# A change to a kernel

A Trainium2 kernel in raw Bass. Each change is traced through the code before it is run; then its result is given, and at the end why.

## The inputs

From the reference program:

~~~python
kernel_name = 'mk_dlrm_tower_d1_rec_r8_26dc84'
~~~

The reference program's inputs, by name, type and shape:

~~~text
dense_ctx: float32 [512, 16]
ids: int32 [512, 26]
tbl_0: float32 [125000, 32]
tbl_1: float32 [1250, 32]
tbl_2: float32 [12500, 32]
tbl_3: float32 [125000, 32]
tbl_4: float32 [125000, 32]
tbl_5: float32 [12500, 32]
tbl_6: float32 [12500, 32]
tbl_7: float32 [125000, 32]
tbl_8: float32 [12500, 32]
tbl_9: float32 [125000, 32]
tbl_10: float32 [12500, 32]
tbl_11: float32 [125000, 32]
tbl_12: float32 [125000, 32]
tbl_13: float32 [1250, 32]
tbl_14: float32 [1000, 32]
tbl_15: float32 [1250, 32]
tbl_16: float32 [12500, 32]
tbl_17: float32 [12500, 32]
tbl_18: float32 [1250, 32]
tbl_19: float32 [1250, 32]
tbl_20: float32 [1000, 32]
tbl_21: float32 [1000, 32]
tbl_22: float32 [1000, 32]
tbl_23: float32 [1250, 32]
tbl_24: float32 [1250, 32]
tbl_25: float32 [1250, 32]
W_top1: float32 [272, 512]
b_top1: float32 [512]
W_top2: float32 [512, 256]
b_top2: float32 [256]
W_top3: float32 [256, 1]
L0_rec_W1: float32 [128, 26, 26]
L0_rec_b1: float32 [128]
L0_rec_W2: float32 [128, 128, 26]
L0_rec_b2: float32 [128]
~~~

## The kernel

This version passes the check below.

~~~python
import concourse.bass as bass
from concourse import mybir
from contextlib import ExitStack
B, F, K, H = 512, 26, 32, 128
P = 128
TILES = B // P
Q = P // K
CH = P // Q
NA, NB = 14, 12
HA, HB = NA // 2, NB // 2
ONE = F
NF = F + 1
WA, WB = 3, 2
SA, SB = WA + 1, WB + 1
QA, QB = HA * SA, HB * SB + HB // 2
IA, IB = 2 * QA, 2 * QB
PA = IA + HA * HA
PBO = IB + 1 + HB * HB
RB = PBO + NB
CROSS = PA + PBO
PAIRS = CROSS + NB * NA
PK = 64
XA, XB = HA + WA, HB + WB
EB = 2 * XA
EW = EB + 2 * XB
COL_ONE, COL_B = NA, NA + 1
GB = NB // 2
D_IN, M1, M2 = 16, 512, 256
EG = 4
NE = CH // EG
PARTS = ((0, 8), (8, 24))
L1_AT = 2
BANK = 512
def pair_columns():
    half_a = [(x, (x + s - WA) % HA) for s in range(SA) for x in range(HA)]
    half_b = [(x, (x + s) % HB) for s in range(SB) for x in range(HB)] + [(x, x + SB) for x in range(HB // 2)]
    shifted = lambda pairs, f: [(x + f, y + f) for x, y in pairs]
    across = lambda f, n: [(f + x, f + n + y) for x in range(n) for y in range(n)]
    a = half_a + shifted(half_a, HA) + across(0, HA)
    b = shifted(half_b, NA) + shifted(half_b, NA + HB) + [(ONE, ONE)] + across(NA, HB)
    return a + b + [(a, NA + b) for b in range(NB) for a in range(NA)]
def build(nc, ids, tables, w1_xy, w1_yx, w2, b2, dense, wt1, bt1, wt2, bt2, wt3, ident_in, out):
    fp32, i32 = mybir.dt.float32, mybir.dt.int32
    ALU, ACT = mybir.AluOpType, mybir.ActivationFunctionType
    ctx = ExitStack()
    with ctx:
        def sb(name, shape, dt=fp32):
            return ctx.enter_context(nc.sbuf_tensor(name, shape, dt))
        def sem(name):
            return ctx.enter_context(nc.semaphore(name))
        idx = sb("idx", [P, TILES, F], i32)
        rows = sb("rows", [P, F, K])
        ex = sb("ex", [P, CH, EW])
        bd = sb("bd", [P, CH, Q, NF])
        prod = sb("prod", [P, CH, PA + RB])
        TA = sb("TA", [PA, 1 + NB, P])
        TB = sb("TB", [RB, NA + 1, P])
        PTA = sb("PTA", [PK + IA, HA, P])
        PTB = sb("PTB", [PK + IB + 1, HB, P])
        gram = sb("gram", [GB * NA, 2, P])
        w1a = sb("w1a", [H, PAIRS])
        w1b = sb("w1b", [H, PAIRS])
        w1s = sb("w1s", [H, PAIRS])
        w2s = sb("w2s", [H, F, H])
        Fw = sb("Fw", [H, F, CROSS])
        Fa = sb("Fa", [H, 2 * XA, NB, 2 * XA])
        Fb = sb("Fb", [H, 2 * XB, 2 * XB, NA])
        Fa1 = sb("Fa1", [H, XA, XA, HA])
        Fa2 = sb("Fa2", [H, XA, HA, XA])
        Fb1 = sb("Fb1", [H, XB, XB, HB])
        Fb2 = sb("Fb2", [H, XB, HB, XB])
        wA = sb("wA", [PA, NB, H])
        wB = sb("wB", [PBO, NA, H])
        wPA = sb("wPA", [PK + IA, HA, H])
        wPB = sb("wPB", [PK + IB + 1, HB, H])
        v1 = sb("v1", [P, 4, H])
        ident = sb("identity", [P, P])
        b2s = sb("b2s", [H, 1])
        b2k = sb("b2k", [H, 1])
        den = sb("den", [D_IN, B])
        t1 = sb("t1", [P, 3, M1])
        t2 = sb("t2", [P, M1 // P, M2])
        t3 = sb("t3", [P, M2 // P])
        c1 = sb("c1", [P, M1 // P])
        c2 = sb("c2", [P, M2 // P])
        Z = sb("Z", [P, 2, P])
        hd = sb("hd", [P, M1 // P, B])
        h1 = sb("h1", [P, M1 // P, P])
        h2 = sb("h2", [P, M2 // P, P])
        Y = sb("Y", [1, B])
        scrap = sb("scrap", [1, 1])
        ps = [ctx.enter_context(nc.psum_tensor(f"ps{i}", [P, BANK], fp32)) for i in range(8)]
        psA, psB = ps[0:2], ps[2:4]
        psZ = ps[5], ps[4]
        psH1, psH2 = ps[6:8]
        psY = psH2[0:1, M2:M2 + P]
        psV = ps[3]
        ids_in, pairs_in, ident_in_sb = sem("ids_in"), sem("pairs_in"), sem("identity_in")
        W2_CUTS = ((NA, NA + 4), (NA + 4, F), (0, NA // 2), (NA // 2, NA))
        w2_in = [sem(f"w2_part{n}_in") for n in range(len(W2_CUTS))]
        top_in = sem("top_in")
        a_rows, b_rows = sem("a_rows_gathered"), sem("b_rows_gathered")
        a_taken, b_taken = sem("a_rows_transposed"), sem("b_rows_transposed")
        b2_in, b2_ready = sem("b2_in"), sem("b2_ready")
        cleared, ones_set, gap_set = sem("cleared"), sem("ones_set"), sem("gaps_set")
        w1_sum, w1_ready = sem("w1_summed"), sem("w1_ready")
        f_done = sem("f_in_psum")
        f_kept = [sem("f_in_sbuf_by_act"), sem("f_in_sbuf_by_dve")]
        tr_done = sem("transposed_in_psum")
        tr_kept = [sem("transposed_in_sbuf_by_act"), sem("transposed_in_sbuf_by_dve")]
        v_done, v_kept = sem("z1_weights_in_psum"), sem("z1_weights_in_sbuf")
        a_wrapped, b_wrapped = sem("a_fields_repeated"), sem("b_fields_repeated")
        bd_a, bd_b = sem("a_fields_in_block_diagonal"), sem("b_fields_in_block_diagonal")
        a_prods, b_prods = sem("a_products_ready"), sem("b_products_ready")
        hd_done, hd_kept, h1_sum = sem("dense_part_in_psum"), sem("dense_part_in_sbuf"), sem("h1_summed")
        a_mom_done, b_mom_done = sem("a_moments_in_psum"), sem("b_moments_in_psum")
        a_mom_kept, b_mom_kept = sem("a_moments_in_sbuf"), sem("b_moments_in_sbuf")
        a1_a2_copies, fold_copies, fold_step = sem("a1_a2_copies"), sem("fold_copies"), sem("fold_step")
        inner_folded, w_folded = sem("inner_weights_folded"), sem("mixed_weights_folded")
        gram_in = sem("gram_in")
        z_done, z_kept = sem("z_in_psum"), sem("z_in_sbuf")
        h1_done, h1_kept = sem("h1_in_psum"), sem("h1_in_sbuf")
        h2_done, h2_kept = sem("h2_in_psum"), sem("h2_in_sbuf")
        y_done, y_kept = sem("y_in_psum"), sem("y_in_sbuf")
        out_done = sem("out_written")
        by_dve = [n % 2 == 1 and n < 14 for n in range(F)]
        taken = lambda n: sum(d == by_dve[n] for d in by_dve[:n + 1])
        f_order = list(range(NA, F)) + list(range(NA))
        def in_banks(slots):
            return [slots[i:i + 4] for i in range(0, len(slots), 4)]
        early = in_banks([("PB", j) for j in range(NA, F)]) + in_banks([("PA", j) for j in range(NA)])
        late = in_banks([("A", j) for j in range(NA, F)]) + in_banks([("B", j) for j in range(NA)])
        banks = early + late
        weights_by_dve = [n >= len(early) and (n - len(early)) % 2 == 1 for n in range(len(banks))]
        weights_taken = lambda n: sum(d == weights_by_dve[n] for d in weights_by_dve[:n + 1])
        block = ctx.enter_context(nc.Block())
        def view(tensor, start, steps):
            base = tensor[:]
            return bass.AP(base.tensor, base.offset + start, [list(base.ap[0])] + ([[s, n] for s, n in steps if n > 1] or [[1, 1]]))
        def diagonal(copy, q, first, width, lo, n, col):
            part = slice(q * K, (q + 1) * K)
            src = ex[part, :, first:first + 2 * width].rearrange("p c (u f) -> p c u f", u=2)[:, :, :, lo:lo + n]
            return copy(bd[part, :, q, col:col + 2 * n].rearrange("p c (u f) -> p c u f", u=2), src)
        def take_f(copy, n):
            j, bank = f_order[n], ps[n % 8]
            copy(Fw[:, j, :], bank[:, 0:CROSS])
            if j < NA:
                mixed = bank[:, CROSS:PAIRS].rearrange("h (b u a) -> h b u a", b=NB, u=2)
                to = Fa[:, j // HA * XA + WA + j % HA].rearrange("h b (u a) -> h b u a", u=2)
                copy(to[:, :, :, 0:WA], mixed[:, :, :, HA - WA:])
                return copy(to[:, :, :, WA:], mixed)
            j -= NA
            mixed = bank[:, CROSS:PAIRS].rearrange("h (u b a) -> h u b a", u=2, a=NA)
            to = Fb[:, j // HB * XB + j % HB].rearrange("h (u b) a -> h u b a", u=2)
            copy(to[:, :, HB:, :], mixed[:, :, 0:WB, :])
            return copy(to[:, :, 0:HB, :], mixed)
        def take_moments(copy, kind, k):
            def put(dst, rows, start, n, col):
                src = (psA if kind == "A" else psB)[k % 2][0:rows, 0:EG * Q * NF]
                return copy(dst[start:start + rows].rearrange("p j (q c) -> p c q j", q=Q)[:, k * EG:(k + 1) * EG],
                            src.rearrange("p (c q j) -> p c q j", c=EG, q=Q)[:, :, :, col:col + n])
            if kind == "A":
                put(TA, PA, 0, 1 + NB, COL_ONE)
                put(PTA, IA, 0, HA, 0)
                return put(PTA, IA, PK, HA, HA)
            put(TB, RB, 0, NA + 1, 0)
            put(PTB, IB + 1, 0, HB, COL_B)
            return put(PTB, IB + 1, PK, HB, COL_B + HB)
        def take_weights(copy, n):
            src = ps[4 + n % 4][:].rearrange("p (s h) -> p s h", h=H)
            runs = []
            for s, (kind, j) in enumerate(banks[n]):
                if kind == "A":
                    place = (wA, 0, PA, j - NA)
                elif kind == "B":
                    place = (wB, 0, PBO, j)
                elif kind == "PA":
                    place = (wPA, j // HA * PK, IA, j % HA)
                else:
                    place = (wPB, (j - NA) // HB * PK, IB + 1, (j - NA) % HB)
                if runs and runs[-1][1][:3] == place[:3]:
                    runs[-1][2] += 1
                else:
                    runs.append([s, place, 1])
            for s, (dst, start, rows, at), count in runs:
                i = copy(dst[start:start + rows, at:at + count, :], src[0:rows, s:s + count, :])
            return i
        @block.sync
        def _(sp):
            sp.dma_start(idx[:], ids.rearrange("(t p) f -> p t f", p=P)).then_inc(ids_in, 16)
            for n, (lo, hi) in enumerate(W2_CUTS):
                sp.dma_start(w2s[:, lo:hi, :], w2[:, lo:hi, :]).then_inc(w2_in[n], 16)
            sp.dma_start(t1[:, 0:2, :], wt1[0:2 * P, :].rearrange("(s p) n -> p s n", p=P)).then_inc(top_in, 16)
            sp.dma_start(t1[0:D_IN, 2, :], wt1[2 * P:2 * P + D_IN, :]).then_inc(top_in, 16)
            sp.dma_start(t2[:], wt2.rearrange("(s p) n -> p s n", p=P)).then_inc(top_in, 16)
            sp.dma_start(t3[:], wt3).then_inc(top_in, 16)
            sp.dma_start(c1[:], bt1).then_inc(top_in, 16)
            sp.dma_start(c2[:], bt2).then_inc(top_in, 16)
            sp.dma_start(den[:], dense).then_inc(top_in, 16)
            with sp.Fori(NE, NE * TILES + 1, NE) as count:
                sp.wait_ge(b_mom_kept, count)
                sp.wait_ge(z_kept, count)
                for b in range(NB):
                    sp.dma_start(gram[b % GB * NA:(b % GB + 1) * NA, b // GB, :],
                                 TB[PBO + b:PBO + b + 1, 0:NA, :]).then_inc(gram_in, 16)
            sp.wait_ge(y_kept, TILES)
            sp.dma_start(out, Y[:]).then_inc(out_done, 16)
            sp.wait_ge(out_done, 16)
        @block.gpsimd
        def _(pool):
            for t in (PTA, PTB):
                nc.gpsimd.memset(t[32:PK], 0.0).then_inc(gap_set, 1)
            pool.wait_ge(ids_in, 16)
            for t in range(TILES):
                for f in range(F):
                    if t > 0 and f == 0:
                        pool.wait_ge(a_taken, t)
                    if t > 0 and f == NA:
                        pool.wait_ge(b_taken, t)
                    nc.gpsimd.indirect_dma_start(
                        rows[:, f, :], None, tables[f],
                        bass.IndirectOffsetOnAxis(ap=idx[:, t, f:f + 1], axis=0),
                    ).then_inc(a_rows if f < NA else b_rows, 16)
        @block.vector
        def _(dve):
            nc.vector.memset(bd[:], 0.0).then_inc(cleared, 1)
            dve.wait_ge(pairs_in, 32)
            nc.vector.tensor_tensor(w1s[:], w1a[:], w1b[:], ALU.add).then_inc(w1_sum, 1)
            dve.wait_ge(w1_sum, 1)
            for c, step, n in ((WA * HA, QA, HA), (PA, QB, HB), (PA + IB, 1, 1)):
                for_both = [(step, 2), (1, n)] if n > 1 else [(1, 1)]
                nc.vector.tensor_copy(view(w1s, c, for_both), view(w1a, c, for_both)).then_inc(w1_ready, 1)
            nc.vector.memset(prod[:, :, PA + IB:PA + IB + 1], 1.0).then_inc(ones_set, 1)
            dve.wait_ge(cleared, 1)
            for q in range(Q):
                nc.vector.memset(bd[q * K:(q + 1) * K, :, q, COL_ONE:COL_ONE + 1], 1.0).then_inc(ones_set, 1)
            for t in (wPA, wPB):
                nc.vector.memset(t[32:PK], 0.0).then_inc(ones_set, 1)
            for n in range(F):
                if by_dve[n]:
                    dve.wait_ge(f_done, n + 1)
                    take_f(nc.vector.tensor_copy, n).then_inc(f_kept[1], 1)
            dve.wait_ge(b2_in, 16)
            nc.vector.tensor_scalar(b2k[:], b2s[:], float(K), None, ALU.mult).then_inc(b2_ready, 1)
            def circle(c0, chunks, col, e0, wrap, shifts, n):
                return nc.vector.tensor_tensor(
                    view(prod, c0 * (PA + RB) + col, [(PA + RB, chunks), (n, shifts), (1, n)]),
                    view(ex, c0 * EW + e0, [(EW, chunks), (0, shifts), (1, n)]),
                    view(ex, c0 * EW + e0 - wrap, [(EW, chunks), (1, shifts), (1, n)]), ALU.mult)
            def across(c0, chunks, col, e0, e1, n):
                return nc.vector.tensor_tensor(
                    view(prod, c0 * (PA + RB) + col, [(PA + RB, chunks), (n, n), (1, n)]),
                    view(ex, c0 * EW + e0, [(EW, chunks), (1, n), (0, n)]),
                    view(ex, c0 * EW + e1, [(EW, chunks), (0, n), (1, n)]), ALU.mult)
            def halves(lo, hi, width):
                first = 0 if width == XA else EB
                return ex[:, :, first:first + 2 * width].rearrange("p c (u f) -> p c u f", u=2)[:, :, :, lo:hi]
            def arrive_a(t):
                dve.wait_ge(a_rows, 16 * NA * t + 16 * NA)
                for u in range(2):
                    i = nc.vector.transpose(ex[:, :, u * XA + WA:(u + 1) * XA].rearrange("p c f -> p f c"),
                                            rows[:, u * HA:(u + 1) * HA, :])
                i.then_inc(a_taken, 1)
            def part_a(t, used):
                dve.wait_ge(a_taken, t + 1)
                nc.vector.tensor_copy(halves(0, WA, XA), halves(HA, XA, XA)).then_inc(a_wrapped, 1)
                if used is not None:
                    dve.wait_ge(b_mom_done, used)
                for q in range(Q):
                    diagonal(nc.vector.tensor_copy, q, 0, XA, WA, HA, 0).then_inc(bd_a, 1)
                across(0, CH, IA, WA, XA + WA, HA)
                dve.wait_ge(a_wrapped, t + 1)
                for u in range(2):
                    i = circle(0, CH, u * QA, u * XA + WA, WA, SA, HA)
                i.then_inc(a_prods, 1)
            def part_b(t):
                dve.wait_ge(b_rows, 16 * NB * t + 16 * NB)
                for u in range(2):
                    i = nc.vector.transpose(ex[:, :, EB + u * XB:EB + u * XB + HB].rearrange("p c f -> p f c"),
                                            rows[:, NA + u * HB:NA + (u + 1) * HB, :])
                i.then_inc(b_taken, 1)
                dve.wait_ge(b_taken, t + 1)
                nc.vector.tensor_copy(halves(HB, XB, XB), halves(0, WB, XB)).then_inc(b_wrapped, 1)
                dve.wait_ge(b_wrapped, t + 1)
                for c0, chunks in PARTS:
                    c = slice(c0, c0 + chunks)
                    nc.vector.tensor_copy(prod[:, c, PA + PBO:PA + RB].rearrange("p c (u f) -> p c u f", u=2),
                                          halves(0, HB, XB)[:, c])
                    across(c0, chunks, PA + IB + 1, EB, EB + XB, HB)
                    for u in range(2):
                        e0, col = EB + u * XB, PA + u * QB
                        circle(c0, chunks, col, e0, 0, SB, HB)
                        i = nc.vector.tensor_tensor(
                            prod[:, c0:c0 + chunks, col + SB * HB:col + QB], ex[:, c0:c0 + chunks, e0:e0 + SB],
                            ex[:, c0:c0 + chunks, e0 + SB:e0 + HB], ALU.mult)
                    i.then_inc(b_prods, 1)
                dve.wait_ge(bd_a, Q * t + Q)
                dve.wait_ge(bd_b, Q * t + Q)
                dve.wait_ge(a_prods, t + 1)
                dve.wait_ge(b_prods, len(PARTS) * t + len(PARTS))
            def first_layer(t):
                dve.wait_ge(h1_done, t + 1)
                nc.vector.tensor_tensor(h1[:], psH1[:].rearrange("p (m n) -> p m n", n=P),
                                        hd[:, :, bass.ds(t * P, P)], ALU.add).then_inc(h1_sum, 1)
                dve.wait_ge(h1_sum, t + 1)
                nc.vector.tensor_scalar(h1[:], h1[:], 0.0, None, ALU.max).then_inc(h1_kept, 1)
            def add(to, steps, source, start, source_steps):
                dst = view(Fw, to, steps)
                return nc.vector.tensor_tensor(dst, dst, view(source, start, source_steps), ALU.add)
            def fold_a(base, n_j, source, start, sj, sx, sy, second):
                full = SA - second
                at, shift = (WA * sx, sy) if not second else (WA * sy, sx)
                return add(base, [(CROSS, n_j), (HA, full), (1, HA)],
                           source, start + at, [(sj, n_j), (shift, full), (sx + sy, HA)])
            def fold_b(base, n_j, source, start, sj, sx, sy, second):
                shift = sy if second else sx
                add(base + second * HB, [(CROSS, n_j), (HB, SB - second), (1, HB)],
                    source, start + second * shift, [(sj, n_j), (shift, SB - second), (sx + sy, HB)])
                return add(base + SB * HB, [(CROSS, n_j), (1, HB // 2)],
                           source, start + SB * shift, [(sj, n_j), (sx + sy, HB // 2)])
            by_half = lambda t, n: t[:].rearrange("h (u j) b a -> h u j (b a)", u=2)
            AJ, BJ = NB * 2 * XA, 2 * XB * NA
            def fold_inside_b(second):
                fold_b((NA + HB) * CROSS + PA, HB, Fb1, 0, 1, XB * HB, HB, second)
                return fold_b(NA * CROSS + PA + QB, HB, Fb2, 0, XB, HB * XB, 1, second)
            def fold_inside_a(second):
                fold_a(HA * CROSS, HA, Fa1, 0, 1, XA * HA, HA, second)
                return fold_a(QA, HA, Fa2, 0, XA, HA * XA, 1, second)
            def fold_mixed_a(second):
                for u in range(2):
                    fold_a(NA * CROSS + u * QA, NB, Fa, u * XA * (AJ + 1), 2 * XA, AJ, 1, second)
                first, other = ((1, HA), (AJ, HA)) if second else ((AJ, HA), (1, HA))
                return add(NA * CROSS + IA, [(CROSS, NB), (HA, HA), (1, HA)], Fa,
                           (XA + WA) * AJ + WA if second else WA * AJ + XA + WA, [(2 * XA, NB), first, other])
            def fold_mixed_b(second):
                for u in range(2):
                    fold_b(PA + u * QB, NA, Fb, u * XB * (BJ + NA), 1, BJ, NA, second)
                first, other = ((NA, HB), (BJ, HB)) if second else ((BJ, HB), (NA, HB))
                return add(PA + IB + 1, [(CROSS, NA), (HB, HB), (1, HB)], Fb,
                           XB * BJ if second else XB * NA, [(1, NA), first, other])
            dve.wait_ge(f_kept[0], sum(not d for d in by_dve[:NB]))
            dve.wait_ge(f_kept[1], sum(by_dve[:NB]))
            nc.vector.tensor_copy(by_half(Fb, XB)[:, :, HB:XB], by_half(Fb, XB)[:, :, 0:WB])
            b_across = Fw[:, NA:F, PA + IB + 1:CROSS]
            for u, to in enumerate((Fb1, Fb2)):
                src = b_across[:, u * HB:(u + 1) * HB].rearrange("h j (x y) -> h j x y", y=HB)
                nc.vector.tensor_copy(to[:, 0:HB, 0:HB, 0:HB], src)
                if u == 0:
                    nc.vector.tensor_copy(to[:, 0:HB, HB:XB, :], src[:, :, 0:WB, :])
                else:
                    nc.vector.tensor_copy(to[:, 0:HB, :, HB:XB], src[:, :, :, 0:WB])
                i = nc.vector.tensor_copy(to[:, HB:XB, 0:HB, 0:HB], src[:, 0:WB])
            i.then_inc(fold_copies, 1)
            dve.wait_ge(fold_copies, 1)
            fold_inside_b(0).then_inc(fold_step, 1)
            dve.wait_ge(fold_step, 1)
            fold_inside_b(1).then_inc(inner_folded, 1)
            arrive_a(0)
            part_a(0, None)
            dve.wait_ge(f_kept[0], F - sum(by_dve))
            dve.wait_ge(f_kept[1], sum(by_dve))
            nc.vector.tensor_copy(by_half(Fa, XA)[:, :, 0:WA], by_half(Fa, XA)[:, :, HA:XA]).then_inc(fold_copies, 1)
            fold_mixed_b(0)
            dve.wait_ge(a1_a2_copies, 1)
            fold_inside_a(0).then_inc(fold_step, 1)
            dve.wait_ge(fold_copies, 2)
            dve.wait_ge(fold_step, 2)
            fold_inside_a(1).then_inc(inner_folded, 1)
            fold_mixed_a(0).then_inc(fold_step, 1)
            def take_b_moments(k, count):
                dve.wait_ge(b_mom_done, count)
                take_moments(nc.vector.tensor_copy, "B", k).then_inc(b_mom_kept, 1)
            part_b(0)
            dve.wait_ge(fold_step, 3)
            for k in range(NE):
                take_b_moments(k, k + 1)
                if k == 0:
                    fold_mixed_a(1)
                if k == 1:
                    fold_mixed_b(1).then_inc(w_folded, 1)
            arrive_a(1)
            for n in range(len(banks)):
                if weights_by_dve[n]:
                    dve.wait_ge(tr_done, n + 1)
                    take_weights(nc.vector.tensor_copy, n).then_inc(tr_kept[1], 1)
            part_a(1, NE)
            part_b(1)
            for k in range(NE):
                take_b_moments(k, NE + k + 1)
                if k == L1_AT + 1:
                    first_layer(0)
            with dve.Fori(2, TILES) as t:
                arrive_a(t)
                part_a(t, NE * t)
                part_b(t)
                for k in range(NE):
                    take_b_moments(k, NE * t + (k + 1))
                    if k == L1_AT + 1:
                        first_layer(t - 1)
            first_layer(TILES - 1)
        @block.scalar
        def _(act):
            act.dma_start(w1a[:], w1_xy).then_inc(pairs_in, 16)
            act.dma_start(w1b[:], w1_yx).then_inc(pairs_in, 16)
            act.dma_start(ident[:], ident_in).then_inc(ident_in_sb, 16)
            act.dma_start(b2s[:], b2).then_inc(b2_in, 16)
            for n in range(F):
                if not by_dve[n]:
                    act.wait_ge(f_done, n + 1)
                    take_f(nc.scalar.copy, n).then_inc(f_kept[0], 1)
            act.wait_ge(f_kept[1], sum(by_dve))
            act.wait_ge(f_kept[0], F - sum(by_dve))
            for u, to in enumerate((Fa1, Fa2)):
                src = Fw[:, u * HA:(u + 1) * HA, IA:PA].rearrange("h j (x y) -> h j x y", y=HA)
                main = to[:, :, WA:, :] if u == 0 else to[:, :, :, WA:]
                nc.scalar.copy(main[:, WA:], src)
                if u == 0:
                    nc.scalar.copy(to[:, WA:, 0:WA, :], src[:, :, HA - WA:, :])
                else:
                    nc.scalar.copy(to[:, WA:, :, 0:WA], src[:, :, :, HA - WA:])
                i = nc.scalar.copy(main[:, 0:WA], src[:, HA - WA:])
            i.then_inc(a1_a2_copies, 1)
            act.wait_ge(v_done, 1)
            for s, n in enumerate((PA, PBO, GB * NA, GB * NA)):
                i = nc.scalar.copy(v1[0:n, s, :], psV[0:n, s * H:(s + 1) * H])
            i.then_inc(v_kept, 1)
            def take_a_moments(k, count):
                act.wait_ge(a_mom_done, count)
                take_moments(nc.scalar.copy, "A", k).then_inc(a_mom_kept, 1)
            def take_z(s, count):
                act.wait_ge(z_done, count)
                nc.scalar.activation(Z[:, s, :], psZ[s][:, 0:P], ACT.Identity,
                                     bias=b2k[:] if s else 0.0).then_inc(z_kept, NE // 2)
            def take_h2(t):
                act.wait_ge(h2_done, t + 1)
                for m in range(M2 // P):
                    i = nc.scalar.activation(h2[:, m, :], psH2[:, m * P:(m + 1) * P], ACT.Relu, bias=c2[:, m:m + 1])
                i.then_inc(h2_kept, 1)
            def take_y(t):
                act.wait_ge(y_done, t + 1)
                nc.scalar.copy(Y[:, bass.ds(t * P, P)], psY).then_inc(y_kept, 1)
            def take_weights_of(group):
                for n in group:
                    if not weights_by_dve[n]:
                        act.wait_ge(tr_done, n + 1)
                        take_weights(nc.scalar.copy, n).then_inc(tr_kept[0], 1)
            def diagonal_b(t):
                act.wait_ge(b_taken, t + 1)
                for q in range(Q):
                    diagonal(nc.scalar.copy, q, EB, XB, 0, HB, COL_B).then_inc(bd_b, 1)
            act.wait_ge(ones_set, 1 + Q + 2)
            take_weights_of(range(len(early)))
            act.wait_ge(top_in, 7 * 16)
            for m in range(M1 // P):
                act.wait_ge(hd_done, m + 1)
                nc.scalar.activation(hd[:, m, :], ps[4 + m][:], ACT.Identity, bias=c1[:, m:m + 1]).then_inc(hd_kept, 1)
            act.wait_ge(gap_set, 2)
            act.wait_ge(cleared, 1)
            act.wait_ge(v_kept, 1)
            nc.scalar.copy(scrap[:], v1[0:1, 0, 0:1]).then_inc(z_kept, NE)
            diagonal_b(0)
            for k in range(NE):
                take_a_moments(k, k + 1)
            take_weights_of(range(len(early), len(banks)))
            act.wait_ge(b2_ready, 1)
            take_z(1, 1)
            take_z(0, 2)
            with act.Fori(0, TILES - 1) as t:
                diagonal_b(t + 1)
                for k in range(NE):
                    take_a_moments(k, NE * t + (NE + k + 1))
                take_h2(t)
                take_z(1, 2 * t + 3)
                take_y(t)
                take_z(0, 2 * t + 4)
            take_h2(TILES - 1)
            take_y(TILES - 1)
        @block.tensor
        def _(pe):
            pe.wait_ge(w1_ready, 3)
            for n, j in enumerate(f_order):
                for m, (lo, hi) in enumerate(W2_CUTS):
                    if j == lo:
                        pe.wait_ge(w2_in[m], 16)
                if n >= 8:
                    pe.wait_ge(f_kept[by_dve[n - 8]], taken(n - 8))
                nc.tensor.matmul(ps[n % 8][:, 0:PAIRS], w2s[:, j, :], w1s[:],
                                 start=True, stop=True).then_inc(f_done, 1)
            pe.wait_ge(ident_in_sb, 16)
            pe.wait_ge(f_kept[0], F - sum(by_dve))
            pe.wait_ge(f_kept[1], sum(by_dve))
            for s, (c, n) in enumerate(((0, PA), (PA, PBO), (CROSS, GB * NA), (CROSS + GB * NA, GB * NA))):
                i = nc.tensor.transpose(psV[0:n, s * H:(s + 1) * H], w1s[:, c:c + n], ident[:])
            i.then_inc(v_done, 1)
            def moments(k, tile, reuse):
                if k == 0:
                    pe.wait_ge(bd_a, Q * tile + Q)
                    pe.wait_ge(bd_b, Q * tile + Q)
                    pe.wait_ge(a_prods, tile + 1)
                for n, (c0, _) in enumerate(PARTS):
                    if k * EG == c0:
                        pe.wait_ge(b_prods, len(PARTS) * tile + (n + 1))
                for bank, col, n, done, kept in ((psA[k % 2], 0, PA, a_mom_done, a_mom_kept),
                                                 (psB[k % 2], PA, RB, b_mom_done, b_mom_kept)):
                    if reuse is not None:
                        pe.wait_ge(kept, reuse)
                    for e in range(EG):
                        c = k * EG + e
                        i = nc.tensor.matmul(bank[0:n, e * Q * NF:(e + 1) * Q * NF], prod[:, c, col:col + n],
                                             bd[:, c, :, :], start=True, stop=True)
                    i.then_inc(done, 1)
            def z2_layer(t):
                pe.wait_ge(a_mom_kept, NE * t + NE)
                pe.wait_ge(b_mom_kept, NE * t + NE)
                pe.wait_ge(z_kept, NE * t + NE)
                terms = ([(wA[:, j, :], TA[:, 1 + j, :]) for j in range(NB)] +
                         [(wB[:, j, :], TB[0:PBO, j, :]) for j in range(NA)] +
                         [(wPA[:, j, :], PTA[:, j, :]) for j in range(HA)] +
                         [(wPB[:, j, :], PTB[:, j, :]) for j in range(HB)])
                for n, (w, x) in enumerate(terms):
                    i = nc.tensor.matmul(psZ[1][:, 0:P], w, x, start=(n == 0), stop=(n == len(terms) - 1))
                i.then_inc(z_done, 1)
            def z1_layer(t):
                nc.tensor.matmul(psZ[0][:, 0:P], v1[0:PA, 0, :], TA[:, 0, :], start=True, stop=False)
                nc.tensor.matmul(psZ[0][:, 0:P], v1[0:PBO, 1, :], TB[0:PBO, NA, :], start=False, stop=False)
                pe.wait_ge(gram_in, 16 * NB * t + 16 * NB)
                for s in range(2):
                    i = nc.tensor.matmul(psZ[0][:, 0:P], v1[0:GB * NA, 2 + s, :], gram[:, s, :],
                                         start=False, stop=(s == 1))
                i.then_inc(z_done, 1)
            def layer1(t):
                pe.wait_ge(z_kept, NE * t + 2 * NE)
                for m in range(M1 // P):
                    o, cols = psH1[:, m * P:(m + 1) * P], slice(m * P, (m + 1) * P)
                    nc.tensor.matmul(o, t1[:, 1, cols], Z[:, 1, :], start=True, stop=False)
                    i = nc.tensor.matmul(o, t1[:, 0, cols], Z[:, 0, :], start=False, stop=True)
                i.then_inc(h1_done, 1)
            def layer2(t):
                pe.wait_ge(h1_kept, t + 1)
                for m in range(M2 // P):
                    for s in range(M1 // P):
                        i = nc.tensor.matmul(psH2[:, m * P:(m + 1) * P], t2[:, s, m * P:(m + 1) * P], h1[:, s, :],
                                             start=(s == 0), stop=(s == M1 // P - 1))
                i.then_inc(h2_done, 1)
            def layer3(t):
                pe.wait_ge(h2_kept, t + 1)
                for s in range(M2 // P):
                    i = nc.tensor.matmul(psY, t3[:, s:s + 1], h2[:, s, :], start=(s == 0), stop=(s == M2 // P - 1))
                i.then_inc(y_done, 1)
            def transpose_weights(group):
                for n in group:
                    if n >= 4:
                        pe.wait_ge(tr_kept[weights_by_dve[n - 4]], weights_taken(n - 4))
                    for s, (kind, j) in enumerate(banks[n]):
                        c, m = {"A": (0, PA), "B": (PA, PBO), "PA": (0, IA), "PB": (PA, IB + 1)}[kind]
                        i = nc.tensor.transpose(ps[4 + n % 4][0:m, s * H:(s + 1) * H], Fw[:, j, c:c + m], ident[:])
                    i.then_inc(tr_done, 1)
            in_b = len(in_banks(range(NB)))
            pe.wait_ge(inner_folded, 1)
            transpose_weights(range(in_b))
            pe.wait_ge(inner_folded, 2)
            transpose_weights(range(in_b, len(early)))
            pe.wait_ge(tr_kept[0], len(early))
            pe.wait_ge(top_in, 7 * 16)
            for m in range(M1 // P):
                nc.tensor.matmul(ps[4 + m][:], t1[0:D_IN, 2, m * P:(m + 1) * P], den[:],
                                 start=True, stop=True).then_inc(hd_done, 1)
            pe.wait_ge(v_kept, 1)
            pe.wait_ge(ones_set, 1 + Q + 2)
            for k in range(NE):
                moments(k, 0, k - 1 if k >= 2 else None)
            pe.wait_ge(w_folded, 1)
            pe.wait_ge(hd_kept, M1 // P)
            transpose_weights(range(len(early), len(banks)))
            for kept, by in ((tr_kept[0], False), (tr_kept[1], True)):
                pe.wait_ge(kept, sum(d == by for d in weights_by_dve))
            z2_layer(0)
            z1_layer(0)
            with pe.Fori(0, TILES - 1) as t:
                for k in range(NE):
                    moments(k, t + 1, NE * t + (NE + max(0, k - 1)))
                    if k == L1_AT:
                        layer1(t)
                layer2(t)
                z2_layer(t + 1)
                layer3(t)
                z1_layer(t + 1)
            layer1(TILES - 1)
            layer2(TILES - 1)
            layer3(TILES - 1)
def kernel(**inputs):
    import numpy as np
    import concourse.bacc as bacc
    from concourse.bass_utils import run_bass_kernel_spmd
    a = {k: np.asarray(v) for k, v in inputs.items()}
    w1, b1 = a["L0_rec_W1"], a["L0_rec_b1"]
    padded = np.zeros((H, NF, NF), w1.dtype)
    padded[:, :F, :F] = w1
    padded[:, F, F] = b1
    x, y = np.array(pair_columns()).T
    arrays = {
        "ids": np.ascontiguousarray(a["ids"]),
        "w1_xy": np.ascontiguousarray(padded[:, x, y]),
        "w1_yx": np.ascontiguousarray(padded[:, y, x]),
        "w2": np.ascontiguousarray(a["L0_rec_W2"].transpose(1, 2, 0)),
        "b2": np.ascontiguousarray(a["L0_rec_b2"].reshape(H, 1)),
        "dense": np.ascontiguousarray(a["dense_ctx"].T),
        "wt1": np.ascontiguousarray(a["W_top1"]),
        "bt1": np.ascontiguousarray(a["b_top1"].reshape(M1 // P, P).T),
        "wt2": np.ascontiguousarray(a["W_top2"]),
        "bt2": np.ascontiguousarray(a["b_top2"].reshape(M2 // P, P).T),
        "wt3": np.ascontiguousarray(a["W_top3"].reshape(M2 // P, P).T),
        "ident": np.eye(P, dtype=np.float32),
    }
    for f in range(F):
        arrays[f"tbl_{f}"] = np.ascontiguousarray(a[f"tbl_{f}"])
    nc = bacc.Bacc("TRN2", target_bir_lowering=False, num_devices=1)
    ap = {n: nc.dram_tensor(n, v.shape, mybir.dt.from_np(v.dtype), kind="ExternalInput").ap() for n, v in arrays.items()}
    out = nc.dram_tensor("y", (1, B), mybir.dt.float32, kind="ExternalOutput").ap()
    build(nc, ap["ids"], [ap[f"tbl_{f}"] for f in range(F)], ap["w1_xy"], ap["w1_yx"], ap["w2"], ap["b2"],
          ap["dense"], ap["wt1"], ap["bt1"], ap["wt2"], ap["bt2"], ap["wt3"], ap["ident"], out)
    r = run_bass_kernel_spmd(nc, [arrays], core_ids=[0])
    return r.results[0]["y"].reshape(B, 1)
~~~

## The check

Each version is built for the chip and then run in the instruction-level simulator with its race detector on. The run must end, and the outputs must be finite and agree with the reference within bounds. A version can fail by a data race, a semaphore race, a deadlock, NaN or inf, wrong values, a read of memory that it has not written, or a refusal by the build. The simulator fills memory that was never written with NaN and refuses most reads of bytes that still belong to an earlier tile. The race detector takes semaphore waits and drains, with what follows from them, as order. Queue order serves between TensorE's matmuls and transposes, except in the row-tile case below; on another engine it does not order a compute instruction's write after an earlier compute instruction's read, whatever the distance. It also counts as data races, when nothing orders them, two engines on one PSUM bank and 32-partition quadrant, reads included; two matmuls from different row tiles of one tiling mode into one bank and quadrant; and two Pool instructions in which different Q7 cores both read or both write the same 16 partitions, the cores being counted from each operand's start partition. A wait on an engine's compute instruction covers its earlier compute instructions. Most reads of SBUF or PSUM bytes last written under another tensor's name are refused, padding included.

## Change 1, to the kernel above

~~~diff
--- before.py
+++ after.py
@@ -282,6 +282,8 @@
                 dve.wait_ge(b_taken, t + 1)
                 nc.vector.tensor_copy(halves(HB, XB, XB), halves(0, WB, XB)).then_inc(b_wrapped, 1)
                 dve.wait_ge(b_wrapped, t + 1)
+                for q in range(Q):
+                    diagonal(nc.vector.tensor_copy, q, EB, XB, 0, HB, COL_B).then_inc(bd_b, 1)
                 for c0, chunks in PARTS:
                     c = slice(c0, c0 + chunks)
                     nc.vector.tensor_copy(prod[:, c, PA + PBO:PA + RB].rearrange("p c (u f) -> p c u f", u=2),
@@ -424,6 +426,10 @@
             for s, n in enumerate((PA, PBO, GB * NA, GB * NA)):
                 i = nc.scalar.copy(v1[0:n, s, :], psV[0:n, s * H:(s + 1) * H])
             i.then_inc(v_kept, 1)
+            act.wait_ge(top_in, 7 * 16)
+            for m in range(M1 // P):
+                act.wait_ge(hd_done, m + 1)
+                nc.scalar.activation(hd[:, m, :], ps[4 + m][:], ACT.Identity, bias=c1[:, m:m + 1]).then_inc(hd_kept, 1)
             def take_a_moments(k, count):
                 act.wait_ge(a_mom_done, count)
                 take_moments(nc.scalar.copy, "A", k).then_inc(a_mom_kept, 1)
@@ -444,21 +450,12 @@
                     if not weights_by_dve[n]:
                         act.wait_ge(tr_done, n + 1)
                         take_weights(nc.scalar.copy, n).then_inc(tr_kept[0], 1)
-            def diagonal_b(t):
-                act.wait_ge(b_taken, t + 1)
-                for q in range(Q):
-                    diagonal(nc.scalar.copy, q, EB, XB, 0, HB, COL_B).then_inc(bd_b, 1)
             act.wait_ge(ones_set, 1 + Q + 2)
             take_weights_of(range(len(early)))
-            act.wait_ge(top_in, 7 * 16)
-            for m in range(M1 // P):
-                act.wait_ge(hd_done, m + 1)
-                nc.scalar.activation(hd[:, m, :], ps[4 + m][:], ACT.Identity, bias=c1[:, m:m + 1]).then_inc(hd_kept, 1)
             act.wait_ge(gap_set, 2)
             act.wait_ge(cleared, 1)
             act.wait_ge(v_kept, 1)
             nc.scalar.copy(scrap[:], v1[0:1, 0, 0:1]).then_inc(z_kept, NE)
-            diagonal_b(0)
             for k in range(NE):
                 take_a_moments(k, k + 1)
             take_weights_of(range(len(early), len(banks)))
@@ -466,7 +463,6 @@
             take_z(1, 1)
             take_z(0, 2)
             with act.Fori(0, TILES - 1) as t:
-                diagonal_b(t + 1)
                 for k in range(NE):
                     take_a_moments(k, NE * t + (NE + k + 1))
                 take_h2(t)
@@ -492,6 +488,10 @@
             for s, (c, n) in enumerate(((0, PA), (PA, PBO), (CROSS, GB * NA), (CROSS + GB * NA, GB * NA))):
                 i = nc.tensor.transpose(psV[0:n, s * H:(s + 1) * H], w1s[:, c:c + n], ident[:])
             i.then_inc(v_done, 1)
+            pe.wait_ge(top_in, 7 * 16)
+            for m in range(M1 // P):
+                nc.tensor.matmul(ps[4 + m][:], t1[0:D_IN, 2, m * P:(m + 1) * P], den[:],
+                                 start=True, stop=True).then_inc(hd_done, 1)
             def moments(k, tile, reuse):
                 if k == 0:
                     pe.wait_ge(bd_a, Q * tile + Q)
@@ -549,7 +549,9 @@
                 i.then_inc(y_done, 1)
             def transpose_weights(group):
                 for n in group:
-                    if n >= 4:
+                    if n < 4:
+                        pe.wait_ge(hd_kept, n + 1)
+                    else:
                         pe.wait_ge(tr_kept[weights_by_dve[n - 4]], weights_taken(n - 4))
                     for s, (kind, j) in enumerate(banks[n]):
                         c, m = {"A": (0, PA), "B": (PA, PBO), "PA": (0, IA), "PB": (PA, IB + 1)}[kind]
@@ -560,17 +562,11 @@
             transpose_weights(range(in_b))
             pe.wait_ge(inner_folded, 2)
             transpose_weights(range(in_b, len(early)))
-            pe.wait_ge(tr_kept[0], len(early))
-            pe.wait_ge(top_in, 7 * 16)
-            for m in range(M1 // P):
-                nc.tensor.matmul(ps[4 + m][:], t1[0:D_IN, 2, m * P:(m + 1) * P], den[:],
-                                 start=True, stop=True).then_inc(hd_done, 1)
             pe.wait_ge(v_kept, 1)
             pe.wait_ge(ones_set, 1 + Q + 2)
             for k in range(NE):
                 moments(k, 0, k - 1 if k >= 2 else None)
             pe.wait_ge(w_folded, 1)
-            pe.wait_ge(hd_kept, M1 // P)
             transpose_weights(range(len(early), len(banks)))
             for kept, by in ((tr_kept[0], False), (tr_kept[1], True)):
                 pe.wait_ge(kept, sum(d == by for d in weights_by_dve))
~~~

### Trace

1. Hunks in order.
 - `part_b`: four DVE `diagonal(...)` copies are added, `ex` B fields into `bd`, incrementing `bd_b`.
 - ACT: the `hd` activations (ps[4..7], `top_in`, `hd_done`, `hd_kept`) move up behind `v_kept`.
 - ACT: `diagonal_b` goes, with its call for tile 0 and its in-loop call, and with its wait on `b_taken`.
 - PE: the dense matmuls move up behind `v_done`.
 - `transpose_weights`: for n < 4 it waits `hd_kept` n+1.
 - PE: `tr_kept[0]` ≥ 7, the old `top_in` wait and `hd_kept` ≥ 4 are removed.

2. New DVE copies: operands. Source and destination both lie on partitions q*32 to q*32+31 in SBUF, so the quadrants agree and the copy is legal. The `ex` bytes come from the two B transposes, covered by `dve.wait_ge(b_taken, t + 1)`. The destination was cleared under `cleared`, waited before the ones were set. Columns COL_B = 15..26 miss the ones in column 14.

3. Do the new `bd` writes overtake PE reads of the previous tile? For t = 1, `part_a(1, NE)` waits `b_mom_done` ≥ 8... the value needs NE: CH = 32, EG = 4, so NE = 8. Each B increment follows that group's A and B matmuls, so all reads of tile 0 are covered. For t = 2 and 3 the counts are 16 and 24. The next `ex` overwrite follows `dve.wait_ge(bd_b, Q * t + Q)`, which covers the DVE reads. No race here.

4. `bd_b` values: 4, 8, 12, 16 after tiles 0..3, from one engine only. PE waits Q*tile+Q, the same numbers. No wait can be met by other increments.

5. Dense matmuls moved up. PE has by then waited `f_kept[0]` ≥ 19 and `f_kept[1]` ≥ 7, so ps[4..7] have been evacuated. `psV` is ps[3], a different bank. `top_in` reaches 112 from SP alone. ACT takes `v_done`, then `hd_done` 1..4, with PE depending on nothing ACT does later, so there is no cycle.

6. Early transposes: `len(early)` = 3 + 4 = 7. For n = 0..3 the target is ps[4+n], read by the `hd` activation numbered n+1, and `hd_kept` n+1 is waited. For n = 4 the wait is `tr_kept[0]` ≥ 1; for n = 7 it is ≥ 4 and for n = 8 ≥ 5. The removed waits are replaced for these banks. `hd` as read in `first_layer` follows `h1_done`, and PE waited `hd_kept` 4 at n = 3. That part holds.

7. What else did ACT's `diagonal_b(0)` carry? Before the change ACT ran `act.wait_ge(gap_set, 2)`, then the diagonals incremented `bd_b`; DVE and PE both waited on `bd_b`. That chain put Pool's `nc.gpsimd.memset(t[32:PK], 0.0)` on PTA and PTB ahead of everything DVE did after `part_b(0)`. Now DVE itself increments `bd_b`, so the chain is cut.

8. Does DVE write those bytes? QB = 6*3 + 3 = 21, IB = 42. `put(PTB, IB + 1, 0, HB, COL_B)` writes rows 0..42 of PTB, and the Pool memset covers rows 32..63. Rows 32..42 overlap, in the columns of chunk group k. These are two writes by different engines.

9. Is there another path from `gap_set` to DVE's first `take_b_moments(0, 1)`? It waits `b_mom_done` ≥ 1. PE before `moments(0, 0, None)` has waited `bd_a`, `bd_b`, `a_prods`, `b_prods` (all DVE), `v_kept`, `ones_set`, `tr_kept[0]` ≥ 3 and `hd_kept`. Every ACT increment among these precedes ACT's `gap_set` wait. DVE's own ACT waits, `f_kept[0]` and `a1_a2_copies`, are earlier still. The first link is at k = 2, through `a_mom_kept` ≥ 1; k = 0 and k = 1 run without it.

10. Could `a_rows` or `b_rows` order it? Pool issues the gathers after the memsets, with only `ids_in` waited between, and the increments come from the DMAs, not from a Pool engine instruction. The Trainium skill's PSUM page separates work handed to an engine from its completion: a sequencer's progress shows dispatch only. Its GPSIMD page says consecutive Pool instructions do not hold each other back. No wait or drain ties the memsets to the gathers, so the gather semaphores do not prove the memsets done.

11. Remaining places. ACT's PTA writes still follow its own `gap_set` wait. PE's read of the PTB gap in `z2_layer(0)` follows `z_kept` ≥ 8, from the scrap copy after `gap_set`. In the ACT loop, TA and PTA reuse is covered by `take_z` waiting `z_done` 2t+2. None of these adds a fault.

12. Weighing: the PSUM moves and the `bd` handover hold. The PTB write by DVE at k = 0 against Pool's memset of rows 32..42 has lost its only printed order. In time the memset runs far earlier, so values would likely be right, but the detector goes by order. The forecast is a data race; the doubt is whether the detector lets a Pool-issued gather's completion cover the earlier memsets.

Verdict before the run: it fails with a data race (chance of passing: 24 in 100).

### Result

The version failed with a data race.

~~~text
RaceCondition: Single-core race (core 0)
WRITE(PTB) without proper synchronization with prior op WRITE(PTB) which is Pool instruction #6, but this WRITE is only synchronized with Pool instructions through #4.
Prior Instruction I-91 :  PL Memset out=[dt.float32@PTB_set+24576:[[768, 32], [1, 768]]] mode=Const constant=0  update:S[gaps_set]++1
Current Instruction I-537 : DVE TensorCopy out=[dt.float32@PTB_set:[[768, 43], [1, 4], [32, 4], [128, 6]]] in=[dt.float32@ps2_set+15:[[512, 43], [27, 16], [1, 6]]] 
~~~

## Trying a fix

Steps 7 to 9 found this fault. Prior I-91 is Pool's gap memset of `PTB`, Pool instruction #6; current I-537 is DVE's 43-row copy from ps2, ordered only through Pool #4. DVE needs its own `gap_set` wait before tile 0's first moments copy.

~~~diff
--- before.py
+++ after.py
@@ -375,4 +375,5 @@
             part_b(0)
             dve.wait_ge(fold_step, 3)
+            dve.wait_ge(gap_set, 2)
             for k in range(NE):
                 take_b_moments(k, k + 1)
~~~

The wait stands before every DVE write of `PTB`, and count 2 covers both Pool memsets, so rows 32 to 42 are ordered. Pool raises `gap_set` before it waits for anything, so no cycle arises. ACT keeps its own wait for `PTA`. The remaining risk is another order once carried by ACT's `bd_b`; the `hd`, PSUM, `bd` and `ex` hazards each appear covered by printed waits. A pass is likely. Chance of passing: 93 in 100.

The patched version passed the check.

The run confirms that the patched version passes the whole check; it was not run on a chip. The patch cures the fault with a completion wait and gives up no part of the change, only DVE's freedom to start these copies before Pool's memsets end. "DVE needs its own `gap_set` wait" is too strong: a PE wait on `gap_set` ahead of `moments(0, ...)` would also order the copies, through `b_mom_done`.

## Why change 1 failed

The rule, from the check's statement, is that only waits and drains, with what follows from them, order two engines' writes.

Before the change, ACT passed `act.wait_ge(gap_set, 2)` ahead of `diagonal_b(0)`, and DVE awaited the resulting `bd_b` at the end of `part_b(0)`. The Trainium skill's "Trainium Architecture — The Big Picture" calls unsynchronised access to the same memory a real hazard; a late memset would zero moments. Whether it could land that late on a chip remains unclear.

The trace in hindsight. Steps 7 to 9 decided it and hold. The memset's start agrees with them: 24576 / 768 = 32. The result settles the doubt of step 12: the completion of the Pool-issued gathers does not cover the earlier memset of PTB. Step 12's remark that values would likely be right was not tested. The patched version passes with DVE still filling the B diagonals and the dense matmuls still early, which agrees with the steps that cleared those parts.

To carry over. When work that signals a semaphore moves to another engine, list the earlier waits that the old signaller had passed, and check that each consumer of that semaphore still has a path to those that its own accesses need, set-up memsets included.
